# A change to a kernel

A Trainium2 kernel in Tile. Each change is traced through the code before it is run; then its result is given, and at the end why.

## The inputs

From the reference program:

~~~python
kernel_name = 'mk_cond_seq_d2_seqx_r2_9f001e'
~~~

The reference program's inputs, by name, type and shape:

~~~text
x: float32 [8, 512, 512]
cond_1024: float32 [8, 512]
mask_BxSxSx11_ik0: int32 [8, 512, 512, 11]
L0_cond_W_self: float32 [512, 1024]
L0_cond_b_self: float32 [512]
L0_cond_w_bias: float32 [11]
L0_cond_b_bias: float32 []
L0_cond_Wq: float32 [2, 512, 512]
L0_cond_bq: float32 [2, 512]
L0_cond_Wk: float32 [2, 512, 512]
L0_cond_bk: float32 [2, 512]
L0_cond_Wout: float32 [2, 16, 32, 512]
L0_cond_bout: float32 [2, 512]
L1_cond_ln_g: float32 [512]
L1_cond_ln_b: float32 [512]
L1_cond_Wg: float32 [512, 512]
L1_cond_bg: float32 [512]
L1_cond_Wb: float32 [512, 512]
L1_cond_bb: float32 [512]
L1_cond_Wqkv: float32 [1536, 512]
L1_cond_bqkv: float32 [1536]
L1_cond_Wp: float32 [512, 512]
L1_cond_bp: float32 [512]
L1_cond_W1: float32 [2048, 512]
L1_cond_b1: float32 [2048]
L1_cond_W2: float32 [512, 2048]
L1_cond_b2: float32 [512]
~~~

## The kernel

This version passes the check below.

~~~python
import math
from contextlib import ExitStack
import concourse.bass as bass
import concourse.tile as tile
from concourse import mybir
from concourse.masks import make_identity
from concourse._compat import with_exitstack
F32 = mybir.dt.float32
BF16 = mybir.dt.bfloat16
I32 = mybir.dt.int32
AF = mybir.ActivationFunctionType
ALU = mybir.AluOpType
AX = mybir.AxisListType
PSUM = bass.MemoryType.PSUM
DRAM = bass.MemoryType.DRAM
B, N, F = 8, 512, 512
P = 128
C = N // P
H = 16
DH = F // H
HG = H // 4
NG = 20
D2 = 2 * NG
HM = H * D2
KB = HM // P
L = 11
BH = B // 2
MH = BH * NG
BIG = 9000000000000000.0
EPS = 1e-05
COLS = ["bk0", "bk1", "bq0", "bq1", "bg", "bb", "ln_g", "ln_b", "b_q", "b_k"]
ROW_BP, ROW_BV, ROW_BOUT, ROW_SELF = 0, 1, 2, 4
@with_exitstack
def graph_then_self_attention(ctx: ExitStack, tc: tile.TileContext, x, cond_t, adj, w_self_t, wq, wk_t,
                              wout_t, wg_t, wb_t, wqkv_t, wp_t, cols, rows, edge, out):
    nc = tc.nc
    def blocks(ap):
        return ap.rearrange("(c p) f -> p c f", p=P)
    const = ctx.enter_context(tc.tile_pool(name="const", bufs=1))
    dram = ctx.enter_context(tc.tile_pool(name="dram", bufs=1, space=DRAM))
    ident = const.tile([P, P], F32, name="ident")
    make_identity(nc, ident)
    vec = const.tile([P, len(COLS), C], F32, name="vec")
    col = {name: vec[:, i, :] for i, name in enumerate(COLS)}
    edge_bc = const.tile([P, L + 1], F32, name="edge_bc")
    minus_half = const.tile([P, C], F32, name="minus_half")
    nc.vector.memset(minus_half, -0.5)
    gates_t = const.tile([P, 2, C, B], F32, name="gates_t")
    gates = dram.tile([B, 2, F], F32, name="gates")
    mid = dram.tile([B, N, F], F32, name="mid")
    c_d = dram.tile([B, 6, F], BF16, name="c_d")
    q_d = dram.tile([B, 3, HM], BF16, name="q_d")
    vo_d = dram.tile([B, 2, NG, F], F32, name="vo_d")
    with ExitStack() as l0:
        w0 = l0.enter_context(tc.tile_pool(name="w0", bufs=1))
        xp = l0.enter_context(tc.tile_pool(name="xp", bufs=3))
        two = l0.enter_context(tc.tile_pool(name="two", bufs=2))
        three = l0.enter_context(tc.tile_pool(name="three", bufs=3))
        pro = l0.enter_context(tc.tile_pool(name="pro", bufs=1))
        wring = l0.enter_context(tc.tile_pool(name="wring", bufs=4))
        ps = l0.enter_context(tc.tile_pool(name="ps0", bufs=4, space=PSUM))
        ps_p = l0.enter_context(tc.tile_pool(name="ps_p", bufs=2, space=PSUM))
        l0.enter_context(tc.manual_schedule())
        def bank(name):
            return ps.tile([P, 512], F32, tag="bank", name=name)
        def pair(name):
            return ps_p.tile([P, 2, 512], F32, tag="pair", name=name)
        def weight(name, src):
            t = wring.tile([P, C, F], F32, tag="w", name=name)
            nc.sync.dma_start(t, blocks(src))
            return t
        cond_sb = pro.tile([P, C, B], F32, name="cond_sb")
        nc.sync.dma_start(cond_sb, blocks(cond_t))
        x_kv = wring.tile([MH, 2, F], F32, tag="w", name="x_kv")
        for i in range(2):
            for b in range(BH):
                nc.sync.dma_start(x_kv[NG * b:NG * (b + 1), i, :], x[BH * i + b, 0:NG, :])
        wc = weight("wc", w_self_t[F:2 * F, :])
        ws = w0.tile([P, C, F], F32, name="ws")
        nc.sync.dma_start(ws, blocks(w_self_t[0:F, :]))
        nc.sync.dma_start(vec, cols.rearrange("p (k c) -> p k c", c=C))
        nc.sync.dma_start(edge_bc, edge.partition_broadcast(P))
        def room(name):
            return w0.tile([P, 3 * C * HM], F32, tag="kq3", name=name)
        early = room("early")
        cw = early[:B + 1, 0:F]
        nc.sync.dma_start(cw[B:B + 1, :], rows[ROW_SELF:ROW_SELF + 1, :])
        X = {}
        def load_x(b):
            X[b] = xp.tile([P, C, F], F32, tag="x", name=f"x_{b}")
            nc.sync.dma_start(X[b], blocks(x[b]))
        load_x(0)
        A1, WK = {}, {}
        def load_a1(half, c, i):
            a1 = pro.tile([MH, P // 2, L], I32, tag="a1", bufs=3, name=f"a1_{half}_{c}_{i}")
            at = c * P + i * (P // 2)
            for b in range(BH):
                nc.gpsimd.dma_start(a1[NG * b:NG * (b + 1)], adj[BH * half + b, 0:NG, at:at + P // 2, :])
            A1[half, c, i] = a1
        for d in range(2):
            WK[d] = weight(f"wk{d}", wk_t[d])
        ones = const.tile([1, P], F32, name="ones")
        nc.vector.memset(ones, 1.0)
        ones_b = const.tile([3, P], BF16, name="ones_b")
        nc.vector.memset(ones_b, 1.0)
        head = pro.tile([P, 4], F32, name="head")
        nc.vector.memset(head, 0.0)
        for j in range(4):
            nc.vector.memset(head[DH * j:DH * (j + 1), j:j + 1], 1.0)
        def edges(src, parts, n, mask, bias, tag):
            total = pro.tile([P, n], F32, tag=f"{tag}_total", name=f"{tag}_total") if tag == "e1" else \
                two.tile([P, n], F32, tag=f"{tag}_total", bufs=1, name=f"{tag}_total")
            nc.vector.tensor_reduce(total[:parts], src, AX.X, ALU.add)
            nc.vector.tensor_scalar(mask, total[:parts], 0.0, None, ALU.is_gt)
            prod = pro.tile([P, n, L], F32, tag=f"{tag}_prod", name=f"{tag}_prod") if tag == "e1" else \
                two.tile([P, n, L], F32, tag=f"{tag}_prod", bufs=1, name=f"{tag}_prod")
            nc.vector.tensor_tensor(prod[:parts], src, edge_bc[:parts, None, 0:L].to_broadcast([parts, n, L]), ALU.mult)
            nc.vector.tensor_reduce(total[:parts], prod[:parts], AX.X, ALU.add)
            nc.vector.tensor_scalar(bias, total[:parts], edge_bc[:parts, L:L + 1], None, ALU.add)
        mask1 = w0.tile([P, B, C, NG], F32, name="mask1")
        add1 = w0.tile([P, B, C, NG], F32, name="add1")
        def incoming(half, c):
            both = pro.tile([MH, 2, P], F32, tag="both", name=f"both_{half}_{c}")
            for i in range(2):
                load_a1(half, c, i)
            for i in range(2):
                at = slice(i * P // 2, (i + 1) * P // 2)
                edges(A1[half, c, i], MH, P // 2, both[:, 0, at], both[:, 1, at], "e1")
            pt = bank(f"pt_{half}_{c}")
            for i, dst in enumerate((mask1, add1)):
                nc.tensor.transpose(pt[:, i * P:i * P + MH], both[:, i, :], ident[:MH, :MH])
                nc.scalar.copy(dst[:, BH * half:BH * (half + 1), c, :],
                               pt[:, i * P:i * P + MH].rearrange("p (b m) -> p b m", b=BH))
        def three_terms(src, terms, rest):
            left = src
            for i in range(3):
                nc.vector.tensor_copy(terms[:, i], left)
                if i < 2:
                    nc.vector.tensor_tensor(rest, left, terms[:, i], ALU.subtract)
                    left = rest
        pcw = bank("pcw")
        for k in range(C):
            nc.tensor.matmul(pcw[:B, :], cond_sb[:, k, :], wc[:, k, :], start=(k == 0), stop=(k == C - 1))
        nc.scalar.copy(cw[:B, :], pcw[:B, :])
        c_terms = early[:B + 1, 2 * F:2 * F + 3 * F // 2].bitcast(BF16).rearrange("p (i n) -> p i n", i=3)
        three_terms(cw, c_terms, early[:B + 1, F:2 * F])
        for i in range(3):
            nc.sync.dma_start(c_d[:, i, :], c_terms[0:B, i, :])
            for b in range(B):
                nc.sync.dma_start(c_d[b:b + 1, 3 + i, :], c_terms[B:B + 1, i, :])
        c_all = early[:6, 4 * F:8 * F].bitcast(BF16).rearrange("p (b n) -> p b n", b=B)
        nc.sync.dma_start(c_all, c_d.rearrange("b i n -> i b n"))
        def live_rows(src, parts, n, dst, name):
            sums = two.tile([P, n, 1], F32, tag=f"sums{n}", name=f"sums_{name}")
            nc.vector.tensor_reduce(sums[:parts], src, AX.X, ALU.add)
            lt = two.tile([P, n, 6], F32, tag=f"lt{n}", name=f"lt_{name}")
            nc.gpsimd.memset(lt, 1.0)
            nc.vector.tensor_scalar(lt[:parts, :, 0:3], sums[:parts].to_broadcast([parts, n, 3]), 0.0, None, ALU.not_equal)
            pl = bank(f"pl_{name}")
            for c in range(n):
                nc.tensor.transpose(pl[:6, c * parts:(c + 1) * parts], lt[:parts, c, :], ident[:parts, :parts])
            nc.scalar.copy(dst, pl[:6, :n * parts])
        vtk = early[:, 8 * F:8 * F + 2 * C * MH].rearrange("p (c m) -> p c m", c=C)
        for i in range(2):
            pv = bank(f"pvk_{i}")
            for f in range(C):
                nc.tensor.transpose(pv[:, f * MH:(f + 1) * MH], x_kv[:, i, f * P:(f + 1) * P], ident[:MH, :MH])
            (nc.scalar.copy if i else nc.vector.tensor_copy)(
                vtk[:, :, i * MH:(i + 1) * MH], pv[:, :C * MH].rearrange("p (f m) -> p f m", f=C))
        live_kv = pro.tile([6, 2 * MH], BF16, name="live_kv")
        live_rows(x_kv, MH, 2, live_kv, "kv")
        VT, LIVE, SF, CR, QR = {}, {}, {}, {}, {}
        def turn_x(b, f):
            if f == 0:
                VT[b] = two.tile([P, C, N], F32, tag="vt", bufs=1, name=f"vt_{b}")
            pv = bank(f"pv_{b}_{f}")
            for c in range(C):
                nc.tensor.transpose(pv[:, c * P:(c + 1) * P], X[b][:, c, f * P:(f + 1) * P], ident)
            nc.scalar.copy(VT[b][:, f, :], pv)
        def live_of(b):
            CR[b] = two.tile([6, F], BF16, tag="c_row", name=f"c_row_{b}")
            nc.sync.dma_start(CR[b], c_d[b])
            LIVE[b] = two.tile([6, N], BF16, tag="live", name=f"live_{b}")
            live_rows(X[b], P, C, LIVE[b], f"{b}")
        def self_feat(b, f):
            if f == 0:
                SF[b] = two.tile([P, C, N], F32, tag="sf", name=f"sf_{b}")
            psf = bank(f"psf_{b}_{f}")
            cut = slice(f * P, (f + 1) * P)
            for k in range(C):
                nc.tensor.matmul(psf, ws[:, k, cut], VT[b][:, k, :], start=(k == 0), stop=False)
            nc.tensor.matmul(psf, CR[b][:, cut], LIVE[b], start=False, stop=True)
            (nc.scalar.copy if f % 2 else nc.vector.tensor_copy)(SF[b][:, f, :], psf)
        sfk = pro.tile([P, C, 2 * MH], F32, name="sfk")
        psk = [pair(f"psk_{i}") for i in range(2)]
        for f in range(C):
            o = psk[f // 2][:, f % 2, :2 * MH]
            cut = slice(f * P, (f + 1) * P)
            for k in range(C):
                nc.tensor.matmul(o, ws[:, k, cut], vtk[:, k, :], start=(k == 0), stop=False)
        for f in range(C):
            for b in range(B):
                at = slice(b * NG, (b + 1) * NG)
                nc.tensor.matmul(psk[f // 2][:, f % 2, at], c_all[:, b, f * P:(f + 1) * P], live_kv[:, at],
                                 start=False, stop=(b == B - 1))
            if f % 2:
                nc.vector.tensor_copy(sfk[:, f - 1:f + 1, :], psk[f // 2][:, :, :2 * MH])
        live_of(0)
        for f in range(C):
            turn_x(0, f)
        load_x(1)
        for f in range(C):
            self_feat(0, f)
        kt = pro.tile([P, 2, HG, 2 * MH], F32, name="kt")
        later = room("later")
        bout = later[:1, 4 * HM * 2:4 * HM * 2 + 2 * F].rearrange("p (d n) -> p d n", d=2)
        nc.sync.dma_start(bout, rows[ROW_BOUT:ROW_BOUT + 2, :].unsqueeze(0))
        nk = B * HG * D2
        kqb = later[:4, 0:nk]
        for d in range(2):
            for g2 in range(2):
                pk = pair(f"pk_{d}_{g2}")
                for g in (2 * g2, 2 * g2 + 1):
                    o = pk[:, g % 2, :2 * MH]
                    for k in range(C):
                        nc.tensor.matmul(o, WK[d][:, k, g * P:(g + 1) * P], sfk[:, k, :], start=(k == 0), stop=(k == C - 1))
                    nc.vector.tensor_scalar(kt[:, d, g, :], o, col[f"bk{d}"][:, g:g + 1], 1.0 / math.sqrt(DH), ALU.add, ALU.mult)
        for d in range(2):
            bqh = pro.tile([P, HG, 4], F32, tag="bqh", bufs=2, name=f"bqh_{d}")
            for g in range(HG):
                nc.vector.tensor_scalar(bqh[:, g, :], head, col[f"bq{d}"][:, g:g + 1], None, ALU.mult)
            pb = pair(f"pb_{d}")
            for g in range(HG):
                nc.tensor.matmul(pb[:4, g // 2, (g % 2) * 2 * MH:(g % 2 + 1) * 2 * MH], bqh[:, g, :], kt[:, d, g, :],
                                 start=True, stop=True)
            for g in range(HG):
                nc.scalar.copy(kqb.rearrange("p (b g e) -> p b g e", b=B, g=HG)[:, :, g, d * NG:(d + 1) * NG],
                               pb[:4, g // 2, (g % 2) * 2 * MH:(g % 2 + 1) * 2 * MH].rearrange("p (b m) -> p b m", b=B))
        q_terms = later[:4, 2 * nk:2 * nk + 3 * nk // 2].bitcast(BF16).rearrange("p (i n) -> p i n", i=3)
        three_terms(kqb, q_terms, later[:4, nk:2 * nk])
        for i in range(3):
            for j in range(4):
                nc.sync.dma_start(q_d[:, i].rearrange("b (g j e) -> b g j e", g=HG, j=4)[:, :, j, :].unsqueeze(0),
                                  q_terms[j:j + 1, i, :].rearrange("p (b g e) -> p b g e", b=B, g=HG))
        KQ = {}
        def keys(half):
            wq_sb = [weight(f"wq{d}_{half}", wq[d]) for d in range(2)]
            most = room(f"kq3_{half}").rearrange("p (b f e) -> p b f e", b=3, f=C)
            last = two.tile([P, C, HM], F32, tag="kq1", name=f"kq1_{half}")
            for i in range(3):
                KQ[BH * half + i] = most[:, i]
            KQ[BH * half + 3] = last
            n = 0
            for f in range(C):
                for d in range(2):
                    pq = [pair(f"pq_{half}_{f}_{d}_{i}") for i in range(2)]
                    for g in range(HG):
                        for j in range(4):
                            on = slice(DH * j, DH * (j + 1))
                            nc.tensor.matmul(pq[j // 2][:, j % 2, g * MH:(g + 1) * MH], wq_sb[d][on, g, f * P:(f + 1) * P],
                                             kt[on, d, g, half * MH:(half + 1) * MH], start=True, stop=True)
                    for j in range(4):
                        src = pq[j // 2][:, j % 2, :HG * MH].rearrange("p (g b m) -> p g b m", g=HG, b=BH)
                        n += 1
                        copy = nc.scalar.copy if n % 2 else nc.vector.tensor_copy
                        copy(most[:, :, f, :].rearrange("p b (g j e) -> p g j b e", g=HG, j=4)[:, :, j, :, d * NG:(d + 1) * NG],
                             src[:, :, 0:3, :])
                        copy(last[:, f, :].rearrange("p (g j e) -> p g j e", g=HG, j=4)[:, :, j, d * NG:(d + 1) * NG],
                             src[:, :, 3, :])
        vo = w0.tile([P, 2, KB, P], F32, name="vo")
        nc.gpsimd.memset(vo, 0.0)
        WO = {}
        def out_weights(d, half):
            if half == 0:
                WO[d] = weight(f"wo{d}", wout_t[d])
            pw = bank(f"pw_{d}_{half}")
            for k in range(C):
                nc.tensor.matmul(pw[:MH, :], sfk[:, k, half * MH:(half + 1) * MH], WO[d][:, k, :], start=(k == 0), stop=False)
            nc.tensor.matmul(pw[:MH, :], ones[:, :MH], bout[:, d, :], start=False, stop=True)
            vot = pro.tile([MH, F], F32, tag="vot", bufs=2, name=f"vot_{d}_{half}")
            nc.scalar.copy(vot, pw[:MH, :])
            for b in range(BH):
                nc.sync.dma_start(vo_d[BH * half + b, d], vot[NG * b:NG * (b + 1), :])
        def load_vo(b):
            src = vo_d[b].rearrange("d m f -> (d m) f")
            for h in range(H):
                r, end = h * D2, (h + 1) * D2
                while r < end:
                    i = r // P
                    to = min(end, (i + 1) * P)
                    at = DH * h - 96 * i
                    nc.sync.dma_start(vo[r - i * P:to - i * P, b % 2, i, at:at + DH],
                                      src[r - h * D2:to - h * D2, DH * h:DH * (h + 1)])
                    r = to
        MASK, ADD = {}, {}
        def outgoing(b):
            QR[b] = two.tile([3, HM], BF16, tag="q_row", name=f"q_row_{b}")
            nc.sync.dma_start(QR[b], q_d[b])
            m0 = two.tile([P, C, NG], F32, tag="m0", bufs=1, name=f"m0_{b}")
            s0 = two.tile([P, C, NG], F32, tag="s0", bufs=1, name=f"s0_{b}")
            for i in range(2):
                on = slice(2 * i, 2 * i + 2)
                a0 = two.tile([P, 2, NG * L], I32, tag="a0", name=f"a0_{b}_{i}")
                nc.gpsimd.dma_start(a0, adj[b, i * N // 2:(i + 1) * N // 2, 0:NG, :].rearrange("(c p) m l -> p c (m l)", p=P))
                edges(a0.rearrange("p c (m l) -> p (c m) l", l=L), P, 2 * NG,
                      m0[:, on].rearrange("p c m -> p (c m)"), s0[:, on].rearrange("p c m -> p (c m)"), "e0")
            MASK[b] = two.tile([P, C, 2, NG], F32, tag="mask", name=f"mask_{b}")
            ADD[b] = two.tile([P, C, 2, NG], F32, tag="add", name=f"add_{b}")
            for d, (m, s) in enumerate(((m0, s0), (mask1[:, b], add1[:, b]))):
                nc.gpsimd.tensor_copy(MASK[b][:, :, d, :], m)
                far = two.tile([P, C, NG], F32, tag="far", bufs=1, name=f"far_{b}_{d}")
                nc.gpsimd.tensor_scalar(far, m, 1.0, BIG, ALU.subtract, ALU.mult)
                nc.gpsimd.tensor_tensor(ADD[b][:, :, d, :], s, far, ALU.add)
        T, WT = {}, {}
        def scores0(b, c):
            cut = slice(c * P, (c + 1) * P)
            pss = pair(f"pss_{b}_{c}")
            for i in range(2):
                on = slice(i * HM // 2, (i + 1) * HM // 2)
                o = pss[:, i, :HM // 2]
                for k in range(C):
                    nc.tensor.matmul(o, SF[b][:, k, cut], KQ[b][:, k, on], start=(k == 0), stop=False)
                nc.tensor.matmul(o, ones_b, QR[b][:, on], start=False, stop=True)
            t = three.tile([P, H, D2], F32, tag="t", name=f"t_{b}_{c}")
            nh = H // 2
            for i in range(2):
                nc.vector.tensor_tensor(t[:, i * nh:(i + 1) * nh], pss[:, i, :HM // 2].rearrange("p (h e) -> p h e", h=nh),
                                        MASK[b][:, c, None].rearrange("p o d m -> p o (d m)").to_broadcast([P, nh, D2]), ALU.mult)
            nc.gpsimd.tensor_tensor(t, t, ADD[b][:, c, None].rearrange("p o d m -> p o (d m)").to_broadcast([P, H, D2]), ALU.add)
            T[b, c] = t
        def softmax0(b, c):
            t = T[b, c]
            tv = t.rearrange("p h (d m) -> p (h d) m", d=2)
            top = three.tile([P, 2 * H, 1], F32, tag="top", name=f"top_{b}_{c}")
            nc.vector.tensor_reduce(top, tv, AX.X, ALU.max)
            nc.gpsimd.tensor_tensor(tv, tv, top.to_broadcast([P, 2 * H, NG]), ALU.subtract)
            nc.scalar.activation(tv, tv, AF.Exp)
            den = three.tile([P, 2 * H, 1], F32, tag="den", name=f"den_{b}_{c}")
            nc.vector.tensor_reduce(den, tv, AX.X, ALU.add)
            nc.vector.reciprocal(den, den)
            nc.gpsimd.tensor_tensor(tv, tv, den.to_broadcast([P, 2 * H, NG]), ALU.mult)
        def turn_weights(b, c):
            flat = T[b, c].rearrange("p h e -> p (h e)")
            pt = pair(f"ptw_{b}_{c}").rearrange("p a n -> p (a n)")
            for i in range(KB):
                nc.tensor.transpose(pt[:, i * P:(i + 1) * P], flat[:, i * P:(i + 1) * P], ident)
            wt = two.tile([P, KB, P], F32, tag="wt", name=f"wt_{b}_{c}")
            nc.scalar.copy(wt, pt[:, :KB * P].rearrange("p (i n) -> p i n", i=KB))
            WT[b, c] = wt
        def result0(b, c):
            cut = slice(c * P, (c + 1) * P)
            po = bank(f"po_{b}_{c}")
            for g in range(HG):
                nc.tensor.matmul(po[:, g * P:(g + 1) * P], SF[b][:, g, cut], ident, is_transpose=True, start=(g == 0), stop=False)
            for i in range(KB):
                nc.tensor.matmul(po[:, 96 * i:96 * i + P], WT[b, c][:, i, :], vo[:, b % 2, i, :], start=False, stop=(i == KB - 1))
            nc.vector.scalar_tensor_tensor(X[b][:, c, :], po, 0.0, X[b][:, c, :], ALU.max, ALU.add)
            nc.scalar.dma_start(mid[b, c * P:(c + 1) * P, :], X[b][:, c, :])
        def gate_vectors():
            pg = bank("pg")
            for i, (src, name) in enumerate(((wg_t, "wg"), (wb_t, "wb"))):
                w = weight(name, src)
                for f in range(C):
                    at = (i * C + f) * B
                    for k in range(C):
                        nc.tensor.matmul(pg[:, at:at + B], w[:, k, f * P:(f + 1) * P], cond_sb[:, k, :],
                                         start=(k == 0), stop=(k == C - 1))
            gb = pro.tile([P, 2, C, B], F32, name="gb")
            for i, name in enumerate(("bg", "bb")):
                nc.vector.tensor_tensor(gb[:, i], pg[:, i * C * B:(i + 1) * C * B].rearrange("p (c b) -> p c b", b=B),
                                        col[name].unsqueeze(2).to_broadcast([P, C, B]), ALU.add)
            for i, name in enumerate(("ln_g", "ln_b")):
                nc.vector.tensor_tensor(gates_t[:, i], gb[:, 0], col[name].unsqueeze(2).to_broadcast([P, C, B]), ALU.mult)
            nc.vector.tensor_tensor(gates_t[:, 1], gates_t[:, 1], gb[:, 1], ALU.add)
            for i in range(2):
                pr = bank(f"pr_{i}")
                for f in range(C):
                    nc.tensor.transpose(pr[:B, f * P:(f + 1) * P], gates_t[:, i, f, :], ident)
                gate_rows = pro.tile([B, F], F32, tag="vot", bufs=2, name=f"gate_rows_{i}")
                nc.scalar.copy(gate_rows, pr[:B, :])
                nc.sync.dma_start(gates[:, i, :], gate_rows)
        for c in range(C):
            incoming(0, c)
        for d in range(2):
            for half in range(2):
                out_weights(d, half)
        keys(0)
        load_vo(0)
        outgoing(0)
        live_of(1)
        for f in range(C):
            turn_x(1, f)
        load_x(2)
        slots = [(b, c) for b in range(B) for c in range(C)]
        scores0(*slots[0])
        softmax0(*slots[0])
        scores0(*slots[1])
        for n, (b, c) in enumerate(slots):
            if n + 1 < len(slots):
                softmax0(*slots[n + 1])
            if n + 2 < len(slots):
                scores0(*slots[n + 2])
            turn_weights(b, c)
            if c < 2 and b + 1 < B:
                for f in (2 * c, 2 * c + 1):
                    self_feat(b + 1, f)
            if c >= 2 and b + 2 < B:
                for f in (2 * (c - 2), 2 * (c - 2) + 1):
                    turn_x(b + 2, f)
            result0(b, c)
            if c == 0 and b + 1 < B:
                outgoing(b + 1)
            if c == 1:
                if b + 1 < B:
                    load_vo(b + 1)
                if b + 2 < B:
                    live_of(b + 2)
            if c == C - 1 and b + 3 < B:
                load_x(b + 3)
            if b < 2 and c >= 2:
                incoming(1, 2 * b + c - 2)
            if b == 2 and c == 0:
                gate_vectors()
            if b == 3 and c == 1:
                keys(1)
    att_scale = 1.0 / math.sqrt(F)
    w1 = ctx.enter_context(tc.tile_pool(name="w1", bufs=1, reuse_waits="tile"))
    xq = ctx.enter_context(tc.tile_pool(name="xq", bufs=3, reuse_waits="tile"))
    zh = ctx.enter_context(tc.tile_pool(name="zh", bufs=1, reuse_waits="tile"))
    qkp = ctx.enter_context(tc.tile_pool(name="qkp", bufs=10, reuse_waits="tile"))
    vp = ctx.enter_context(tc.tile_pool(name="vp", bufs=2, reuse_waits="tile"))
    aop = ctx.enter_context(tc.tile_pool(name="aop", bufs=6, reuse_waits="tile"))
    gp = ctx.enter_context(tc.tile_pool(name="gp", bufs=1, reuse_waits="tile"))
    op = ctx.enter_context(tc.tile_pool(name="op", bufs=2, reuse_waits="tile"))
    ep = ctx.enter_context(tc.tile_pool(name="ep", bufs=8, reuse_waits="tile"))
    tp = ctx.enter_context(tc.tile_pool(name="tp", bufs=5, reuse_waits="tile"))
    small = ctx.enter_context(tc.tile_pool(name="small", bufs=4, reuse_waits="tile"))
    ps_s = ctx.enter_context(tc.tile_pool(name="ps_s1", bufs=2, space=PSUM))
    ps_g = ctx.enter_context(tc.tile_pool(name="ps_g1", bufs=3, space=PSUM))
    ps_a = ctx.enter_context(tc.tile_pool(name="ps_a1", bufs=1, space=PSUM))
    def bank(name):
        return ps_g.tile([P, 512], F32, tag="bank", name=name)
    wqkv = [w1.tile([P, C, F], F32, tag=f"wqkv{i}", name=f"wqkv{i}") for i in range(3)]
    for i in range(3):
        nc.sync.dma_start(wqkv[i], blocks(wqkv_t[i]))
    wp = w1.tile([P, C, F], F32, name="wp")
    nc.sync.dma_start(wp, blocks(wp_t))
    row_bc = w1.tile([P, 2, F], F32, name="row_bc")
    nc.sync.dma_start(row_bc, rows[0:2, :].partition_broadcast(P))
    def statistics(src, n, name):
        mv = small.tile([P, n, 2], F32, tag=f"mv{n}", name=f"mv_{name}")
        for i in range(n):
            st = small.tile([P, 6], F32, tag="st", name=f"st_{name}_{i}")
            nc.vector.bn_stats(st, src[:, i, :])
            nc.vector.bn_aggr(mv[:, i, :], st)
        rstd = small.tile([P, n], F32, tag=f"rstd{n}", name=f"rstd_{name}")
        nc.vector.tensor_scalar(rstd, mv[:, :, 1], EPS, None, ALU.add)
        nc.gpsimd.tensor_tensor(rstd, rstd, minus_half[:, :n], ALU.pow)
        return mv, rstd
    X, Z, HT, Q, K, V, AO, GATE = {}, {}, {}, {}, {}, {}, {}, {}
    def fetch(b):
        X[b] = xq.tile([P, C, F], F32, tag="xq", name=f"xq_{b}")
        nc.sync.dma_start(X[b], blocks(mid[b]))
    def norm(b):
        mv, rstd = statistics(X[b], C, f"{b}")
        Z[b] = zh.tile([P, C, F], F32, tag="z", name=f"z_{b}")
        for c in range(C):
            nc.vector.tensor_scalar(Z[b][:, c, :], X[b][:, c, :], mv[:, c, 0:1], rstd[:, c:c + 1], ALU.subtract, ALU.mult)
        nc.gpsimd.tensor_tensor(X[b], X[b], row_bc[:, ROW_BP:ROW_BP + 1, :].to_broadcast([P, C, F]), ALU.add)
    def turn(b, f):
        if f == 0:
            HT[b] = zh.tile([P, C, N], F32, tag="ht", name=f"ht_{b}")
        pz = bank(f"pz_{b}_{f}")
        for c in range(C):
            nc.tensor.transpose(pz[:, c * P:(c + 1) * P], Z[b][:, c, f * P:(f + 1) * P], ident)
        nc.scalar.activation(HT[b][:, f, :], pz, AF.Identity, bias=gates_t[:, 1, f, b:b + 1], scale=gates_t[:, 0, f, b:b + 1])
    class Group:
        def __init__(self, name, stationary, moving, after):
            self.name, self.stationary, self.moving, self.after = name, stationary, moving, after
        def half(self, n):
            if n == 0:
                self.out = bank(self.name)
            for k in (2 * n, 2 * n + 1):
                nc.tensor.matmul(self.out, self.stationary(k), self.moving(k), start=(k == 0), stop=(k == C - 1))
            if n == 1:
                self.after(self.out)
    def q_or_k(b, i, f):
        def after(out):
            dst = qkp.tile([P, N], F32, tag="qk", name=f"{'qk'[i]}_{b}_{f}")
            nc.scalar.activation(dst, out, AF.Identity, bias=col["b_q" if i == 0 else "b_k"][:, f:f + 1])
            (Q, K)[i][b, f] = dst
        return Group(f"pqk_{b}_{i}_{f}", lambda k: wqkv[i][:, k, f * P:(f + 1) * P], lambda k: HT[b][:, k, :], after)
    def value(b, c):
        def after(out):
            if c == 0:
                V[b] = vp.tile([P, C, F], F32, tag="v", name=f"v_{b}")
            nc.vector.tensor_tensor(V[b][:, c, :], out, row_bc[:, ROW_BV, :], ALU.add)
        return Group(f"pv1_{b}_{c}", lambda k: HT[b][:, k, c * P:(c + 1) * P], lambda k: wqkv[2][:, k, :], after)
    def project(b, c):
        def after(out):
            if c == 0:
                GATE[b] = gp.tile([P, 2, F], F32, tag="gate", name=f"gate_{b}")
                nc.sync.dma_start(GATE[b], gates[b].partition_broadcast(P))
            gate = GATE[b]
            h1 = X[b][:, c, :]
            nc.vector.tensor_tensor(h1, out, h1, ALU.add)
            mv1, rstd1 = statistics(X[b][:, c:c + 1, :], 1, f"{b}_{c}")
            o = op.tile([P, F], F32, tag="o", name=f"o_{b}_{c}")
            nc.vector.scalar_tensor_tensor(o, h1, mv1[:, 0, 0:1], gate[:, 0, :], ALU.subtract, ALU.mult)
            nc.vector.scalar_tensor_tensor(o, o, rstd1[:, 0:1], h1, ALU.mult, ALU.add)
            nc.gpsimd.tensor_tensor(o, o, gate[:, 1, :], ALU.add)
            nc.sync.dma_start(out_rows(b, c), o)
        return Group(f"ppj_{b}_{c}", lambda k: AO[b, k][:, c * P:(c + 1) * P], lambda k: wp[:, k, :], after)
    def out_rows(b, c):
        return out[b, c * P:(c + 1) * P, :]
    steps = [(b, g, c) for b in range(B) for g in range(HG) for c in range(C)]
    S, E, ET, DEN, PAO = {}, {}, {}, {}, {}
    def scores(n):
        b, g, c = steps[n]
        S[n] = [ps_s.tile([P, 2, N], F32, tag="s", name=f"s_{n}_{pair}") for pair in range(2)]
        for j in range(4):
            on = slice(DH * j, DH * (j + 1))
            nc.tensor.matmul(S[n][j // 2][:, j % 2, :], Q[b, g][on, c * P:(c + 1) * P], K[b, g][on, :], start=True, stop=True)
    TOP = {}
    def tops(n):
        TOP[n] = small.tile([P, 4], F32, tag="top", name=f"top_{n}")
        DEN[n] = small.tile([P, 4], F32, tag="den", name=f"den_{n}")
        for pair in range(2):
            nc.vector.tensor_reduce(TOP[n][:, 2 * pair:2 * pair + 2], S[n][pair], AX.X, ALU.max, negate=True)
    def exps(n):
        E[n] = []
        for j in range(4):
            e = ep.tile([P, N], F32, tag="e", name=f"e_{n}_{j}")
            nc.scalar.activation(e, S[n][j // 2][:, j % 2, :], AF.Exp, bias=TOP[n][:, j:j + 1], accum_out=DEN[n][:, j:j + 1])
            E[n].append(e)
    def normalize(n, pair):
        at = slice(2 * pair, 2 * pair + 2)
        nc.vector.reciprocal(DEN[n][:, at], DEN[n][:, at])
        for j in (2 * pair, 2 * pair + 1):
            nc.gpsimd.tensor_scalar(E[n][j], E[n][j], DEN[n][:, j:j + 1], att_scale, ALU.mult, ALU.mult)
    def turn_probs(n, j):
        pt = bank(f"pt1_{n}_{j}")
        for k in range(C):
            nc.tensor.transpose(pt[:, k * P:(k + 1) * P], E[n][j][:, k * P:(k + 1) * P], ident)
        return pt
    def take_probs(n, j, pt):
        et = tp.tile([P, C, P], F32, tag="et", name=f"et_{n}_{j}")
        if j < 2:
            nc.scalar.copy(et, pt.rearrange("p (k n) -> p k n", k=C))
        else:
            nc.vector.tensor_copy(et, pt.rearrange("p (k n) -> p k n", k=C))
        ET[n, j] = et
    def weigh(n):
        b, g, c = steps[n]
        if c == 0:
            PAO[b, g] = ps_a.tile([P, 512], F32, tag="pao", name=f"pao_{b}_{g}")
        for k in range(C):
            for j in range(4):
                h = 4 * g + j
                nc.tensor.matmul(PAO[b, g][DH * j:DH * (j + 1), c * P:(c + 1) * P], V[b][:, k, DH * h:DH * (h + 1)],
                                 ET[n, j][:, k, :], start=(k == 0), stop=(k == C - 1))
        if c == C - 1:
            AO[b, g] = aop.tile([P, N], F32, tag="ao", name=f"ao_{b}_{g}")
            nc.scalar.copy(AO[b, g], PAO[b, g])
    def work(b):
        first = [project(b - 1, c) for c in range(C)] if b > 0 else []
        then = []
        if b + 1 < B:
            then = [q_or_k(b + 1, 0, 0), q_or_k(b + 1, 1, 0)] + [value(b + 1, c) for c in range(C)]
            then += [q_or_k(b + 1, i, f) for f in range(1, C) for i in range(2)]
        return first, then
    with tc.manual_schedule():
        fetch(0)
        fetch(1)
        norm(0)
        for f in range(C):
            turn(0, f)
        for group in [q_or_k(0, 0, 0), q_or_k(0, 1, 0)] + [value(0, c) for c in range(C)] \
                + [q_or_k(0, i, 1) for i in range(2)]:
            group.half(0)
            group.half(1)
        left = [q_or_k(0, i, f) for f in range(2, C) for i in range(2)]
        scores(0)
        tops(0)
        exps(0)
        for pair in range(2):
            normalize(0, pair)
        for n, (b, g, c) in enumerate(steps):
            at = n % 16
            if at == 0:
                first, then = work(b)
                if b == 0:
                    first = left
            group = first[at] if at < len(first) else None
            if at >= 4 and 16 - at <= len(then):
                group = then[len(then) - (16 - at)]
            more = n + 1 < len(steps)
            if more:
                scores(n + 1)
                tops(n + 1)
            pts = [turn_probs(n, 0), turn_probs(n, 1)]
            take_probs(n, 0, pts[0])
            take_probs(n, 1, pts[1])
            if more:
                exps(n + 1)
            if group:
                group.half(0)
            pts = [turn_probs(n, 2), turn_probs(n, 3)]
            take_probs(n, 2, pts[0])
            if more:
                normalize(n + 1, 0)
            take_probs(n, 3, pts[1])
            if more:
                normalize(n + 1, 1)
            if group:
                group.half(1)
            weigh(n)
            if at == 8 and b + 2 < B:
                fetch(b + 2)
            if at == 0 and b + 1 < B:
                norm(b + 1)
            if at in (2, 3) and b + 1 < B:
                for f in {2: range(0, 2), 3: range(2, C)}[at] if b > 0 else {2: (), 3: range(C)}[at]:
                    turn(b + 1, f)
        for c in range(C):
            group = project(B - 1, c)
            group.half(0)
            group.half(1)
def kernel(**inputs):
    import numpy as np
    import concourse.bacc as bacc
    from concourse.bass_utils import run_bass_kernel_spmd
    a = {k: np.asarray(v) for k, v in inputs.items()}
    def columns(v):
        return v.reshape(C, P).T
    bqkv = a["L1_cond_bqkv"].reshape(F, 3)
    vectors = {
        "bg": a["L1_cond_bg"], "bb": a["L1_cond_bb"],
        "ln_g": a["L1_cond_ln_g"], "ln_b": a["L1_cond_ln_b"], "b_q": bqkv[:, 0], "b_k": bqkv[:, 1],
    }
    for d in range(2):
        vectors[f"bk{d}"] = a["L0_cond_bk"][d]
        vectors[f"bq{d}"] = a["L0_cond_bq"][d]
    arrays = {
        "x": a["x"],
        "cond_t": a["cond_1024"].T,
        "adj": a["mask_BxSxSx11_ik0"],
        "w_self_t": a["L0_cond_W_self"].T,
        "wq": a["L0_cond_Wq"],
        "wk_t": a["L0_cond_Wk"].transpose(0, 2, 1),
        "wout_t": a["L0_cond_Wout"].reshape(2, F, F).transpose(0, 2, 1),
        "wg_t": a["L1_cond_Wg"].T,
        "wb_t": a["L1_cond_Wb"].T,
        "wqkv_t": a["L1_cond_Wqkv"].reshape(F, 3, F).transpose(1, 2, 0),
        "wp_t": a["L1_cond_Wp"].T,
        "cols": np.concatenate([columns(vectors[name]) for name in COLS], axis=1),
        "rows": np.concatenate([a["L1_cond_bp"][None], bqkv[:, 2][None], a["L0_cond_bout"], a["L0_cond_b_self"][None]], axis=0),
        "edge": np.concatenate([a["L0_cond_w_bias"], a["L0_cond_b_bias"].reshape(1)]),
    }
    nc = bacc.Bacc("TRN2", target_bir_lowering=False, num_devices=1)
    given, args = {}, []
    for name, v in arrays.items():
        v = np.ascontiguousarray(v)
        given[f"in_{name}"] = v
        args.append(nc.dram_tensor(f"in_{name}", v.shape, mybir.dt.from_np(v.dtype), kind="ExternalInput").ap())
    args.append(nc.dram_tensor("out", (B, N, F), F32, kind="ExternalOutput").ap())
    with tile.TileContext(nc) as tc:
        graph_then_self_attention(tc, *args)
    r = run_bass_kernel_spmd(nc, [given], core_ids=[0])
    return r.results[0]["out"]
~~~

## The check

Each version is built for the chip and then run in the instruction-level simulator with its race detector on. The run must end, and the outputs must be finite and agree with the reference within bounds. A version can fail by a data race, a semaphore race, a deadlock, NaN or inf, wrong values, a read of memory that it has not written, or a refusal by the build. The simulator fills memory that was never written with NaN and refuses most reads of bytes that still belong to an earlier tile. Tile gives a tile its slot at its first write; tiles of one tag take their slots in the order in which the code first writes them, while other ready work may be reordered; a deadlock over slots is found when the kernel is built. The race detector takes semaphore waits and drains, with what follows from them, as order. Queue order serves between TensorE's matmuls and transposes, except in the row-tile case below; on another engine it does not order a compute instruction's write after an earlier compute instruction's read, whatever the distance. It also counts as data races, when nothing orders them, two engines on one PSUM bank and 32-partition quadrant, reads included; two matmuls from different row tiles of one tiling mode into one bank and quadrant; and two Pool instructions in which different Q7 cores both read or both write the same 16 partitions, the cores being counted from each operand's start partition. A wait on an engine's compute instruction covers its earlier compute instructions. Most reads of SBUF or PSUM bytes last written under another tensor's name are refused, padding included.

## Change 1, to the kernel above

~~~diff
--- before.py
+++ after.py
@@ -92,13 +92,15 @@
         load_x(0)
         A1, WK = {}, {}
         def load_a1(half, c, i):
-            a1 = pro.tile([MH, P // 2, L], I32, tag="a1", bufs=3, name=f"a1_{half}_{c}_{i}")
+            a1 = pro.tile([MH, P // 2, L], I32, tag="a1", bufs=4, name=f"a1_{half}_{c}_{i}")
             at = c * P + i * (P // 2)
             for b in range(BH):
                 nc.gpsimd.dma_start(a1[NG * b:NG * (b + 1)], adj[BH * half + b, 0:NG, at:at + P // 2, :])
             A1[half, c, i] = a1
         for d in range(2):
             WK[d] = weight(f"wk{d}", wk_t[d])
+        for n in range(C):
+            load_a1(0, n // 2, n % 2)
         ones = const.tile([1, P], F32, name="ones")
         nc.vector.memset(ones, 1.0)
         ones_b = const.tile([3, P], BF16, name="ones_b")
@@ -119,13 +121,14 @@
             nc.vector.tensor_scalar(bias, total[:parts], edge_bc[:parts, L:L + 1], None, ALU.add)
         mask1 = w0.tile([P, B, C, NG], F32, name="mask1")
         add1 = w0.tile([P, B, C, NG], F32, name="add1")
-        def incoming(half, c):
-            both = pro.tile([MH, 2, P], F32, tag="both", name=f"both_{half}_{c}")
-            for i in range(2):
-                load_a1(half, c, i)
+        BOTH = {}
+        def incoming_edges(half, c):
+            both = BOTH[half, c] = pro.tile([MH, 2, P], F32, tag="both", bufs=2, name=f"both_{half}_{c}")
             for i in range(2):
                 at = slice(i * P // 2, (i + 1) * P // 2)
                 edges(A1[half, c, i], MH, P // 2, both[:, 0, at], both[:, 1, at], "e1")
+        def incoming(half, c):
+            both = BOTH[half, c]
             pt = bank(f"pt_{half}_{c}")
             for i, dst in enumerate((mask1, add1)):
                 nc.tensor.transpose(pt[:, i * P:i * P + MH], both[:, i, :], ident[:MH, :MH])
@@ -144,18 +147,21 @@
         nc.scalar.copy(cw[:B, :], pcw[:B, :])
         c_terms = early[:B + 1, 2 * F:2 * F + 3 * F // 2].bitcast(BF16).rearrange("p (i n) -> p i n", i=3)
         three_terms(cw, c_terms, early[:B + 1, F:2 * F])
-        for i in range(3):
-            nc.sync.dma_start(c_d[:, i, :], c_terms[0:B, i, :])
-            for b in range(B):
-                nc.sync.dma_start(c_d[b:b + 1, 3 + i, :], c_terms[B:B + 1, i, :])
+        nc.scalar.dma_start(c_d[:, 0:3, :], c_terms[0:B])
+        nc.scalar.dma_start(c_d[:, 3:6, :].rearrange("b i n -> b (i n)").unsqueeze(0),
+                            c_terms[B:B + 1].rearrange("p i n -> p (i n)").unsqueeze(1).to_broadcast([1, B, 3 * F]))
         c_all = early[:6, 4 * F:8 * F].bitcast(BF16).rearrange("p (b n) -> p b n", b=B)
-        nc.sync.dma_start(c_all, c_d.rearrange("b i n -> i b n"))
-        def live_rows(src, parts, n, dst, name):
+        nc.scalar.dma_start(c_all, c_d.rearrange("b i n -> i b n"))
+        LT = {}
+        def live_sums(src, parts, n, name):
             sums = two.tile([P, n, 1], F32, tag=f"sums{n}", name=f"sums_{name}")
             nc.vector.tensor_reduce(sums[:parts], src, AX.X, ALU.add)
             lt = two.tile([P, n, 6], F32, tag=f"lt{n}", name=f"lt_{name}")
             nc.gpsimd.memset(lt, 1.0)
             nc.vector.tensor_scalar(lt[:parts, :, 0:3], sums[:parts].to_broadcast([parts, n, 3]), 0.0, None, ALU.not_equal)
+            LT[name] = lt
+        def live_rows(parts, n, dst, name):
+            lt = LT[name]
             pl = bank(f"pl_{name}")
             for c in range(n):
                 nc.tensor.transpose(pl[:6, c * parts:(c + 1) * parts], lt[:parts, c, :], ident[:parts, :parts])
@@ -168,7 +174,6 @@
             (nc.scalar.copy if i else nc.vector.tensor_copy)(
                 vtk[:, :, i * MH:(i + 1) * MH], pv[:, :C * MH].rearrange("p (f m) -> p f m", f=C))
         live_kv = pro.tile([6, 2 * MH], BF16, name="live_kv")
-        live_rows(x_kv, MH, 2, live_kv, "kv")
         VT, LIVE, SF, CR, QR = {}, {}, {}, {}, {}
         def turn_x(b, f):
             if f == 0:
@@ -181,7 +186,7 @@
             CR[b] = two.tile([6, F], BF16, tag="c_row", name=f"c_row_{b}")
             nc.sync.dma_start(CR[b], c_d[b])
             LIVE[b] = two.tile([6, N], BF16, tag="live", name=f"live_{b}")
-            live_rows(X[b], P, C, LIVE[b], f"{b}")
+            live_rows(P, C, LIVE[b], f"{b}")
         def self_feat(b, f):
             if f == 0:
                 SF[b] = two.tile([P, C, N], F32, tag="sf", name=f"sf_{b}")
@@ -191,6 +196,9 @@
                 nc.tensor.matmul(psf, ws[:, k, cut], VT[b][:, k, :], start=(k == 0), stop=False)
             nc.tensor.matmul(psf, CR[b][:, cut], LIVE[b], start=False, stop=True)
             (nc.scalar.copy if f % 2 else nc.vector.tensor_copy)(SF[b][:, f, :], psf)
+        live_sums(x_kv, MH, 2, "kv")
+        live_sums(X[0], P, C, "0")
+        WQ = {(d, 0): weight(f"wq{d}_0", wq[d]) for d in range(2)}
         sfk = pro.tile([P, C, 2 * MH], F32, name="sfk")
         psk = [pair(f"psk_{i}") for i in range(2)]
         for f in range(C):
@@ -199,18 +207,17 @@
             for k in range(C):
                 nc.tensor.matmul(o, ws[:, k, cut], vtk[:, k, :], start=(k == 0), stop=False)
         for f in range(C):
+            turn_x(0, f)
+        live_rows(MH, 2, live_kv, "kv")
+        live_of(0)
+        incoming_edges(0, 0)
+        for f in range(C):
             for b in range(B):
                 at = slice(b * NG, (b + 1) * NG)
                 nc.tensor.matmul(psk[f // 2][:, f % 2, at], c_all[:, b, f * P:(f + 1) * P], live_kv[:, at],
                                  start=False, stop=(b == B - 1))
             if f % 2:
-                nc.vector.tensor_copy(sfk[:, f - 1:f + 1, :], psk[f // 2][:, :, :2 * MH])
-        live_of(0)
-        for f in range(C):
-            turn_x(0, f)
-        load_x(1)
-        for f in range(C):
-            self_feat(0, f)
+                nc.scalar.copy(sfk[:, f - 1:f + 1, :], psk[f // 2][:, :, :2 * MH])
         kt = pro.tile([P, 2, HG, 2 * MH], F32, name="kt")
         later = room("later")
         bout = later[:1, 4 * HM * 2:4 * HM * 2 + 2 * F].rearrange("p (d n) -> p d n", d=2)
@@ -225,6 +232,9 @@
                     for k in range(C):
                         nc.tensor.matmul(o, WK[d][:, k, g * P:(g + 1) * P], sfk[:, k, :], start=(k == 0), stop=(k == C - 1))
                     nc.vector.tensor_scalar(kt[:, d, g, :], o, col[f"bk{d}"][:, g:g + 1], 1.0 / math.sqrt(DH), ALU.add, ALU.mult)
+        load_x(1)
+        WO = {d: weight(f"wo{d}", wout_t[d]) for d in range(2)}
+        load_x(2)
         for d in range(2):
             bqh = pro.tile([P, HG, 4], F32, tag="bqh", bufs=2, name=f"bqh_{d}")
             for g in range(HG):
@@ -233,18 +243,21 @@
             for g in range(HG):
                 nc.tensor.matmul(pb[:4, g // 2, (g % 2) * 2 * MH:(g % 2 + 1) * 2 * MH], bqh[:, g, :], kt[:, d, g, :],
                                  start=True, stop=True)
+            self_feat(0, 2 * d)
             for g in range(HG):
                 nc.scalar.copy(kqb.rearrange("p (b g e) -> p b g e", b=B, g=HG)[:, :, g, d * NG:(d + 1) * NG],
                                pb[:4, g // 2, (g % 2) * 2 * MH:(g % 2 + 1) * 2 * MH].rearrange("p (b m) -> p b m", b=B))
         q_terms = later[:4, 2 * nk:2 * nk + 3 * nk // 2].bitcast(BF16).rearrange("p (i n) -> p i n", i=3)
         three_terms(kqb, q_terms, later[:4, nk:2 * nk])
+        for f in (1, 3):
+            self_feat(0, f)
         for i in range(3):
             for j in range(4):
-                nc.sync.dma_start(q_d[:, i].rearrange("b (g j e) -> b g j e", g=HG, j=4)[:, :, j, :].unsqueeze(0),
+                nc.scalar.dma_start(q_d[:, i].rearrange("b (g j e) -> b g j e", g=HG, j=4)[:, :, j, :].unsqueeze(0),
                                   q_terms[j:j + 1, i, :].rearrange("p (b g e) -> p b g e", b=B, g=HG))
         KQ = {}
         def keys(half):
-            wq_sb = [weight(f"wq{d}_{half}", wq[d]) for d in range(2)]
+            wq_sb = [WQ[d, half] for d in range(2)]
             most = room(f"kq3_{half}").rearrange("p (b f e) -> p b f e", b=3, f=C)
             last = two.tile([P, C, HM], F32, tag="kq1", name=f"kq1_{half}")
             for i in range(3):
@@ -269,10 +282,7 @@
                              src[:, :, 3, :])
         vo = w0.tile([P, 2, KB, P], F32, name="vo")
         nc.gpsimd.memset(vo, 0.0)
-        WO = {}
         def out_weights(d, half):
-            if half == 0:
-                WO[d] = weight(f"wo{d}", wout_t[d])
             pw = bank(f"pw_{d}_{half}")
             for k in range(C):
                 nc.tensor.matmul(pw[:MH, :], sfk[:, k, half * MH:(half + 1) * MH], WO[d][:, k, :], start=(k == 0), stop=False)
@@ -280,7 +290,7 @@
             vot = pro.tile([MH, F], F32, tag="vot", bufs=2, name=f"vot_{d}_{half}")
             nc.scalar.copy(vot, pw[:MH, :])
             for b in range(BH):
-                nc.sync.dma_start(vo_d[BH * half + b, d], vot[NG * b:NG * (b + 1), :])
+                nc.scalar.dma_start(vo_d[BH * half + b, d], vot[NG * b:NG * (b + 1), :])
         def load_vo(b):
             src = vo_d[b].rearrange("d m f -> (d m) f")
             for h in range(H):
@@ -379,18 +389,25 @@
                 gate_rows = pro.tile([B, F], F32, tag="vot", bufs=2, name=f"gate_rows_{i}")
                 nc.scalar.copy(gate_rows, pr[:B, :])
                 nc.sync.dma_start(gates[:, i, :], gate_rows)
-        for c in range(C):
+        incoming_edges(0, 1)
+        for n in range(C, 2 * C):
+            load_a1(0, n // 2, n % 2)
+        keys(0)
+        for f in range(C):
+            turn_x(1, f)
+        for c in (0, 1):
             incoming(0, c)
+        for c in (2, 3):
+            incoming_edges(0, c)
         for d in range(2):
             for half in range(2):
                 out_weights(d, half)
-        keys(0)
+        live_sums(X[1], P, C, "1")
+        for c in (2, 3):
+            incoming(0, c)
         load_vo(0)
         outgoing(0)
         live_of(1)
-        for f in range(C):
-            turn_x(1, f)
-        load_x(2)
         slots = [(b, c) for b in range(B) for c in range(C)]
         scores0(*slots[0])
         softmax0(*slots[0])
@@ -407,6 +424,8 @@
             if c >= 2 and b + 2 < B:
                 for f in (2 * (c - 2), 2 * (c - 2) + 1):
                     turn_x(b + 2, f)
+                if c == 2:
+                    live_of(b + 2)
             result0(b, c)
             if c == 0 and b + 1 < B:
                 outgoing(b + 1)
@@ -414,13 +433,20 @@
                 if b + 1 < B:
                     load_vo(b + 1)
                 if b + 2 < B:
-                    live_of(b + 2)
+                    live_sums(X[b + 2], P, C, f"{b + 2}")
             if c == C - 1 and b + 3 < B:
                 load_x(b + 3)
-            if b < 2 and c >= 2:
-                incoming(1, 2 * b + c - 2)
+            if b < 2:
+                if c % 2 == 0:
+                    for i in range(2):
+                        load_a1(1, 2 * b + c // 2, i)
+                else:
+                    incoming_edges(1, 2 * b + c // 2)
+            if 1 <= b <= 2 and c % 2 == 0:
+                incoming(1, 2 * (b - 1) + c // 2)
             if b == 2 and c == 0:
                 gate_vectors()
+                WQ.update({(d, 1): weight(f"wq{d}_1", wq[d]) for d in range(2)})
             if b == 3 and c == 1:
                 keys(1)
     att_scale = 1.0 / math.sqrt(F)
~~~

### Trace

1. Diff in order.
- `a1` goes to bufs=4, and four loads are hoisted after `wk1`.
- `incoming` is split into `incoming_edges` (tag `both`, now bufs=2, kept in `BOTH`) and the transposes.
- The `c_d` writes and the `c_all` read move to the scalar queue, with one broadcast source.
- `live_rows` is split, with `live_sums` filling `LT`.
- `wq*_0` loads (tag `w`) go before `psk`.
- `turn_x(0)`, `live_of(0)` and `incoming_edges(0, 0)` go between the two halves of the `psk` accumulation. The `sfk` copy moves to ScalarE.
- `load_x(1)`, `wo0`, `wo1` and `load_x(2)` come after the `pk` loop. `self_feat(0, f)` is spread out.
- The `q_d` and `vo_d` writes move to the scalar queue.
- `keys` takes `WQ`, and `out_weights` takes the preloaded `WO`.
- The prologue calls are reordered: `keys(0)` now precedes `out_weights`.
- The slot loop moves `live_of`, `live_sums`, `load_a1`, `incoming_edges`, `incoming` and the `wq*_1` loads.

2. Is there space? Bytes per partition:
- const: 512+160+48+16+256+512+256 = 1760.
- w0: 8192+30720+2560+2560+5120 = 49152.
- xp: 24576.
- two: 160+1760+336+8192+4096+16384+20480+2560+640+3520+2560+320+5120 = 66128.
- three: 8448.
- pro: 128+11264+16+256+2816+2048+320+2560+5120+128+4096+256 = 29008.
- wring: 32768.

The total is 211840, against about 208 KiB. Rounding the tiny tiles to 32 bytes adds about 160. It fits narrowly.

3. Are the `a1` indices right? For n=0..3, `load_a1(0, n // 2, n % 2)` gives (0,0), (0,1), (1,0), (1,1), filling four slots. `incoming_edges(0, 0)` and `(0, 1)` read them before n=4..7 load c=2 and 3. In the loop, b=0 c=0 loads (1,0) and c=1 reads it. At b=1, c=2 loads (1,3) and c=3 reads it. Each read has its load.

4. Can `both` block with two slots? In the prologue, edges 0 and 1 are written, `incoming` 0 and 1 read them, then edges 2 and 3 follow, then their reads. In the loop, edges (1,0) come at b0c1, (1,1) at b0c3, and `incoming(1,0)` at b1c0. Edges (1,2) then come at b1c1, after that release. `incoming(1,3)` falls at b2c2, before `outgoing(4)` at b3c0 reads `mask1[:, 4]`. No trouble there.

5. Do the new `c_d` DMAs match? The first is [8,3,512] on both sides. In the second, `c_d[:, 3:6, :]` merges to [8,1536] and unsqueezes to [1,8,1536]. The source is row 8, merged to 1536 and broadcast over 8. It keeps dim 0 as its one partition and repeats only the source, which the Trainium skill's DMA page allows ("A source may repeat"). Values agree with the removed loop.

6. Ring `w`, 4 slots: `x_kv`, `wc`, `wk0`, `wk1`. `wq0_0` waits for `wc`, read by `pcw`. `wq1_0` waits for `x_kv`, whose last reader is `live_sums(x_kv, ...)` just above it. `wo0` and `wo1` wait for `wk0` and `wk1`, whose last matmuls are above. `wg` and `wb` replace `wq*_0`, read in `keys(0)`. `wq0_1` and `wq1_1` replace `wo*`. All releases are earlier in the code.

7. PSUM: `psk_0` and `psk_1` hold both `pair` slots while `turn_x(0)`, `live_rows` and `live_of(0)` use only `bank` tiles. Each f has its own bank, so no other `start` clears its bits. The first `pk` waits for the ScalarE copy of `psk_0`, which precedes it.

8. Live rows: `LT["kv"]` and `LT["0"]` are filled before `live_rows` uses them, and `LT["1"]` before `live_of(1)`. For b+2, `live_sums` runs at c=1 and `live_of` at c=2. `vt_0` is read by `self_feat(0, ...)` for f=0,2,1,3 before `turn_x(1, 0)`. `xp` holds x_0, x_1 and x_2 in three slots, and x_3 waits for `result0(0, 3)`. These close.

9. Tag `kq3` has one slot, since `w0` has bufs=1 and `room` gives every tile that tag. Its order is `early`, `later`, `kq3_0`, `kq3_1`. Is `early` finished before `later`? Its last reader is the `c_all` matmul, above the `bout` DMA, so yes.

10. Is `later` finished before `kq3_0`? `later` holds `bout = later[:1, 4 * HM * 2:4 * HM * 2 + 2 * F]`, floats 5120..6143 of 7680. It also holds `kqb`, read by `three_terms`, and `q_terms`, read by the scalar DMAs above. But `bout` is read in `out_weights`: `nc.tensor.matmul(pw[:MH, :], ones[:, :MH], bout[:, d, :], start=False, stop=True)`. Formerly the four `out_weights` calls preceded `keys(0)`. Now the sequence is `keys(0)`, `turn_x(1, f)`, `incoming(0, 0)` and `(0, 1)`, `incoming_edges` 2 and 3, then `out_weights`. The hunk on `out_weights` changes only `WO` and the DMA queue. No copy of `bout` is made elsewhere.

11. Follow `keys(0)`. At f=0, d=0, sixteen matmuls fill `pq_0_0_0_0` and `pq_0_0_0_1`, taking both `pair` slots. The first copy, n=1 on ScalarE, writes `most[:, :, f, :]`. That is the first write of `kq3_0`, so it needs the sole slot, released only after every access of `later`, the four `bout` matmuls included. Those stand behind `keys(0)` on TensorE.

12. Could TensorE reach them anyway? At d=1, `pq_0_0_1_0` needs a `pair` slot, whose release waits for the blocked copies. So TensorE stops at the f=0, d=1 matmuls, and the `bout` matmuls lie further down its queue. The block is under `tc.manual_schedule()`, which holds the written order. The cycle is: copy into `most`, release of `later`, `out_weights` matmul, `keys` matmul at d=1, copy out of `pq`. Even with more PSUM, `vot` copies on ScalarE stand behind the blocked copy. No timing escapes this.

13. Would it be a stale read instead? That needs the slot handed over before the last `bout` read. The release depends on all accessors, so the allocation is what cannot proceed. The overlap in bytes is real too: `most` covers all 7680 floats.

14. Weighing: the layouts, rings and the `both`/`a1` pipelines hold, and space holds narrowly. The single `kq3` slot is demanded by `keys(0)` while `bout` in `later` still has readers after it, on every schedule. The forecast is a slot deadlock found at build, with a stale-tile refusal as the lesser alternative.

Verdict before the run: it deadlocks (chance of passing: 3 in 100).

### Result

The version deadlocked.

~~~text
DeadlockException: Deadlock detected!
Tile pq_0_0_1_0_499 (needed by I-501, InstMatmult from kernel.py::273) is waiting for a slot of tag 'pair' of pool 'ps_p' (bufs=2); all of that tag's slots are held by pq_0_0_0_0_473, pq_0_0_0_1_474.
Tile kq3_0_471 (needed by I-491, InstTensorCopy from kernel.py::279) is waiting for a slot of tag 'kq3' of pool 'w0' (bufs=1); all of that tag's slots are held by later_306.
If the tiles on a line above must be live at the same time, raise bufs= for their tag or give some of them another tag.
  line 693, in kernel: with tile.TileContext(nc) as tc:
~~~

## Trying a fix

Steps 10 to 12 found it: kq3_0_471 waits for later_306, the sole `kq3` buffer, because `bout` inside it is read after `keys(0)`; pq_0_0_1_0_499 then waits behind both full `pair` slots. A repair must take `bout` out of `later`. Tag `sf` has an idle slot until `sf_1`, whereas a new 4096-byte tile would not fit.

~~~diff
--- before.py
+++ after.py
@@ -221,5 +221,5 @@
         kt = pro.tile([P, 2, HG, 2 * MH], F32, name="kt")
         later = room("later")
-        bout = later[:1, 4 * HM * 2:4 * HM * 2 + 2 * F].rearrange("p (d n) -> p d n", d=2)
+        bout = two.tile([1, 2, F], F32, tag="sf", name="bout")
         nc.sync.dma_start(bout, rows[ROW_BOUT:ROW_BOUT + 2, :].unsqueeze(0))
         nk = B * HG * D2
~~~

The last readers of `later` become the `q_d` DMAs, issued before `keys(0)`, so the first copy into `most` can proceed. `bout` and `sf_0` fill the two `sf` slots; `sf_1` is first written in the slot loop, after all four `out_weights` calls. The tag's size stays 8192 bytes, so no space is added. The remaining risk is a second fault behind the deadlock, in the narrow space total or the reordered pipelines; the walk through the rings finds none. Chance of passing: 87 in 100.

The patched version passed the check.

The run confirms that with `bout` out of `later` the build orders the instructions and the check passes; the patched version was not run on a chip. The patch cures the fault and keeps the early `keys(0)` call. Its price is that `sf_1` takes a slot only after the `bout` matmuls, which the code already writes before it. Calling `out_weights` before `keys(0)`, as the original kernel does, is another place to mend, at the cost of part of the new order. So "A repair must take `bout` out of `later`" says too much: a repair can also let the last `bout` read run before the first copy into `most`.

## Why change 1 failed

The rule, from the code and the message: a one-slot tag passes on only when every accessor of its holder has gone, and a read through a view such as `bout` holds the slot of the whole tile. A last reader that cannot run until the next tile's first write has run therefore closes a cycle. Here the `bout` matmuls stand on TensorE behind a matmul that needs a `pair` slot, which only the blocked copies free. Before the change the same lines were safe because the `out_weights` calls were written ahead of `keys(0)`.

On a chip. The build stops while the instructions are being ordered, so no program exists and nothing reaches a chip.

The trace in hindsight. The forecast was right, by the real cause: step 10 found the `bout` readers behind `keys(0)`, and steps 11 and 12 built the cycle. One side argument in step 12 does not hold: "Even with more PSUM, `vot` copies on ScalarE stand behind the blocked copy." They do stand behind it, but they do not touch `later`, so they do not hold its slot. With enough slots in `pair` and `bank` the four `bout` matmuls could run and release it; the limited PSUM slots are part of the cycle (not run).

The space sum of step 2 recounts to 211840. The patched version adds no space, since `bout` borrows a slot of `sf`, and it keeps the `both`/`a1` pipelines and the broadcast `c_d` write, so its pass settles these doubts for the check. The trace named no second fault, and the run showed none.

To carry over. When calls are reordered under `tc.manual_schedule()`, list every view carved from a one-slot tile and check that its last reader is written before the first write of the next tile of that tag, or else that nothing the reader waits for, the instructions ahead of it on its engine included, waits for that write. A small row such as `bout`, tucked into a large shared room, keeps the whole slot held.
